# Edge-row normalisation: the statistics and scales of two edge groups computed together, and the boundary-row fix moved after the main finishing loop

A Trainium2 kernel in raw Bass, reviewed for correctness before it was run.

## The reference

~~~python
import numpy as np
import jax
import jax.numpy as jnp
def _softmax(x, axis=-1):
    return jax.nn.softmax(x, axis=axis)
def _gelu(x):
    return jax.nn.gelu(x, approximate=True)
def _silu(x):
    return jax.nn.silu(x)
def _sigmoid(x):
    return jax.nn.sigmoid(x)
def _layernorm(x, axis=-1, eps=1e-05):
    m = jnp.mean(x, axis=axis, keepdims=True)
    v = jnp.var(x, axis=axis, keepdims=True)
    return (x - m) / jnp.sqrt(v + eps)
def _scatter_add(tgt, idx, src, axis=0):
    return tgt.at[idx].add(src)
def _segment_sum(src, seg, n):
    return jax.ops.segment_sum(src, seg, n)
kernel_name = 'mk_gnn_resnorm_d1_gnn_r64_b99fca'
def setup_inputs(seed: int=0):
    np.random.seed(seed)
    _w = jnp.asarray
    def _rec_inputs():
        import jax
        import jax.numpy as jnp
        _gk = jax.random.key(seed)
        x = -0.000202 + 1 * jax.random.normal(jax.random.fold_in(_gk, 1), (100000, 128), jnp.float32)
        src = jax.random.randint(jax.random.fold_in(_gk, 2), (25000,), 0, 100000, jnp.int32)
        dst = jnp.minimum((100000 * jax.random.uniform(jax.random.fold_in(_gk, 3), (25000,)) ** 2.0).astype(jnp.int32), 99999)
        _o = jnp.argsort(dst, stable=True)
        src = src[_o]
        dst = dst[_o]
        edge_attr_128 = -5.16925e-05 + 1.00005 * jax.random.normal(jax.random.fold_in(_gk, 11), (25000, 128), jnp.float32)
        edge_weight1 = jax.random.uniform(jax.random.fold_in(_gk, 13), (25000, 1), jnp.float32, 0.0, 0.999999)
        return (x, src, dst, edge_attr_128, edge_weight1)
    x, src, dst, edge_attr_128, edge_weight1 = _rec_inputs()
    def _L0_gnn_setup():
        import jax, jax.numpy as jnp
        import numpy as np
        N_NODES = 50000
        N_EDGES = 12500
        IN_CH = 128
        OUT_CH = 128
        EDGE_DIM = 128
        key = jax.random.key(seed)
        ks = jax.random.split(key, 10)
        x = jax.random.normal(ks[0], (N_NODES, IN_CH), dtype=jnp.float32)
        edge_index = jax.random.randint(ks[1], (2, N_EDGES), 0, N_NODES, dtype=jnp.int64)
        edge_attr = jax.random.normal(ks[2], (N_EDGES, EDGE_DIM), dtype=jnp.float32)
        conf = jax.random.uniform(ks[3], (N_EDGES, 1), dtype=jnp.float32)
        d_in = IN_CH * 2 + EDGE_DIM
        s1 = 1.0 / np.sqrt(d_in)
        s2 = 1.0 / np.sqrt(OUT_CH)
        s3 = 1.0 / np.sqrt(OUT_CH + 1)
        W1 = jax.random.uniform(ks[4], (d_in, OUT_CH), jnp.float32, -s1, s1)
        b1 = jax.random.uniform(ks[5], (OUT_CH,), jnp.float32, -s1, s1)
        W2 = jax.random.uniform(ks[6], (OUT_CH, OUT_CH), jnp.float32, -s2, s2)
        b2 = jax.random.uniform(ks[7], (OUT_CH,), jnp.float32, -s2, s2)
        Wa = jax.random.uniform(ks[8], (OUT_CH + 1, 1), jnp.float32, -s3, s3)
        ba = jax.random.uniform(ks[9], (1,), jnp.float32, -s3, s3)
        return {'x': x, 'edge_index': edge_index, 'edge_attr': edge_attr, 'calibrated_vlm_conf': conf, 'W1': W1, 'b1': b1, 'W2': W2, 'b2': b2, 'Wa': Wa, 'ba': ba}
    _L0_gnn_all = _L0_gnn_setup()
    _L0_gnn_in = {k: v for k, v in _L0_gnn_all.items() if k in ('W1', 'b1', 'W2', 'b2', 'Wa', 'ba')}
    del _L0_gnn_all
    return {'x': x, 'src': src, 'dst': dst, 'edge_attr_128': edge_attr_128, 'edge_weight1': edge_weight1, 'L0_gnn_W1': _L0_gnn_in['W1'], 'L0_gnn_b1': _L0_gnn_in['b1'], 'L0_gnn_W2': _L0_gnn_in['W2'], 'L0_gnn_b2': _L0_gnn_in['b2'], 'L0_gnn_Wa': _L0_gnn_in['Wa'], 'L0_gnn_ba': _L0_gnn_in['ba']}
def reference(x, src, dst, edge_attr_128, edge_weight1, L0_gnn_W1, L0_gnn_b1, L0_gnn_W2, L0_gnn_b2, L0_gnn_Wa, L0_gnn_ba):
    import jax
    import jax.numpy as jnp
    def _L0_gnn_ref(x, edge_index, edge_attr, calibrated_vlm_conf, W1, b1, W2, b2, Wa, ba):
        import jax, jax.numpy as jnp
        import numpy as np
        N_NODES = 50000
        N_EDGES = 12500
        IN_CH = 128
        OUT_CH = 128
        EDGE_DIM = 128
        row, col = (edge_index[0], edge_index[1])
        src, tgt = (x[row], x[col])
        msg_input = jnp.concatenate([src, tgt, edge_attr], axis=-1)
        h = jax.nn.relu(msg_input @ W1 + b1)
        msg = h @ W2 + b2
        attn_input = jnp.concatenate([msg, calibrated_vlm_conf], axis=-1)
        attn_weight = jax.nn.sigmoid(attn_input @ Wa + ba)
        gated_msg = msg * attn_weight
        out = jax.ops.segment_sum(gated_msg, col, num_segments=x.shape[0])
        return out
    edge_index = jnp.stack([src, dst])
    x = _layernorm(x + _L0_gnn_ref(x, edge_index, edge_attr_128, edge_weight1, L0_gnn_W1, L0_gnn_b1, L0_gnn_W2, L0_gnn_b2, L0_gnn_Wa, L0_gnn_ba), axis=-1)
    return x
_drawn_inputs = setup_inputs
def setup_inputs(seed=0):
    import zlib
    import numpy as np
    out = dict(_drawn_inputs(seed))
    spreads = {}
    factors = {'edge_weight1': 8.0, 'L0_gnn_b1': 8.0, 'L0_gnn_b2': 3.398, 'L0_gnn_Wa': 8.0}
    for name, (base, spread) in spreads.items():
        noise = np.random.default_rng([zlib.crc32(name.encode()), seed]).standard_normal(out[name].shape)
        drawn = base * np.exp(spread * noise) if base else spread * noise
        out[name] = jnp.asarray(drawn.astype(out[name].dtype))
    for name, factor in factors.items():
        out[name] = (out[name] * factor).astype(out[name].dtype)
    return out
~~~

## The kernel before

This version passed the check below.

Parts that the change does not touch are left out, as marked.

~~~python
from contextlib import ExitStack
import concourse.bass as bass
from concourse import mybir
from concourse.alu_op_type import AluOpType as ALU
ACT = mybir.ActivationFunctionType
F32 = mybir.dt.float32
I32 = mybir.dt.int32
AX_X = mybir.AxisListType.X
P = 128
EPS = 1e-5
FAR = 1 << 20
G = 4
SETS = 4
SLOTS = 6
TRIO = 3
ROWS = 11
STATS = 6
def sizes(n_nodes, n_edges, f):
    tiles = -(-n_edges // P)
    assert tiles % G == 0 and f == P
    groups = tiles // G
    per_part = n_nodes // P
    chunks = per_part // ROWS
    rest = n_nodes - chunks * ROWS * P
    return tiles, groups, chunks * ROWS, chunks, rest
def build(nc, x, src, dstw, attr, conf, W1, b1, W2, b2, Wa, ba, out):
    N, F = x.shape
    T, GROUPS, PER, CHUNKS, REST = sizes(N, src.shape[0] * src.shape[1], F)
    REST_P = 32
    REST_R = REST // REST_P
    assert REST > 0 and REST % REST_P == 0
    ITERS = min(GROUPS // SETS, CHUNKS // SLOTS)
    LAST_GROUPS = range(ITERS * SETS, GROUPS)
    LAST_CHUNKS = CHUNKS - ITERS * SLOTS
    assert len(LAST_GROUPS) == SETS + 1 and TRIO < LAST_CHUNKS <= SLOTS
    QUARTERS = [
        dict(stats=(0, 1, 2), scale=0, late_before=(5,), late_store=(5,), load=1),
        dict(stats=(3,), norm=0, before=(0,), after=(1,), store=(0, 1)),
        dict(stats=(4, 5), scale=1, before=(2,), store=(2,), load=0),
        dict(norm=1, before=(3,), after=(4,), store=(3, 4)),
    ]
    LAST_QUARTERS = [
        dict(QUARTERS[0]),
        dict(stats=(3, 4), scale=1, norm=0, before=(0,), after=(1, 2), store=(0, 1, 2)),
        dict(norm=1, before=(3, 4), store=(3, 4), first=(0,)),
        dict(first=(1,)),
        dict(first=(2, 3)),
    ]
    ROOT = float(F) ** 0.5
    ACT_ROWS = 6
    BESIDE = 8
    ESTEPS = G
    SSTEPS = 13
    RSQRT_BITS = 0x5F3759DF
    with ExitStack() as ctx:
        def sb(name, shape, dt=F32):
            return ctx.enter_context(nc.sbuf_tensor(name, shape, dt))
        def psum(name, shape):
            return ctx.enter_context(nc.psum_tensor(name, shape, F32))
        def sem(name):
            return ctx.enter_context(nc.semaphore(name))
        def sems(name, n):
            return [sem(f"{name}{i}") for i in range(n)]
        ident = sb("ident", [P, P])
        w1 = sb("w1", [P, 3, F])
        b1_col = sb("b1_col", [P, 1])
        w2x = sb("w2x", [P, F + 1])
        b2x = sb("b2x", [1, F + 1])
        b2_col = sb("b2_col", [P, 1])
        wa_col = sb("wa_col", [P, 1])
# ... lines 71 to 73 left out
        dst_f = sb("dst_f", [P, T + 2])
        gather_idx = sb("gather_idx", [P, GROUPS, 2 * G], I32)
        keep = sb("keep", [P, T])
        is_head = sb("is_head", [P, T])
        row_idx = sb("row_idx", [P, T], I32)
        logit_lin = sb("logit_lin", [P, T])
        small = sb("small", [P, 16])
        fall_sum = sb("fall_sum", [P, 1])
        ones_all = sb("ones_all", [P, P])
        fell = sb("fell", [P, 1])
        head_len = sb("head_len", [P, 1])
        head_most = sb("head_most", [1, 2])
        head_count = sb("head_count", [1, 1], I32)
        unsorted = sb("unsorted", [1, 1], I32)
        fix_idx = sb("fix_idx", [P, 2], I32)
        idx_slot = sb("idx_slot", [P, SETS, 2 * G], I32)
        rows = sb("rows", [P, SETS, 2 * G, F])
        attr_in = sb("attr_in", [P, SETS, G, F])
        turned = sb("turned", [P, 2, 3, G * P])
        hid = sb("hid", [P, 2, G * P])
        weight = sb("weight", [P, G])
        gated = sb("gated", [P, SETS, G, F])
        acc = sb("acc", [P, 2, G, F])
        head = sb("head", [P, F])
        e_stats = sb("e_stats", [P, G, STATS])
        e_sc = sb("e_sc", [P, SETS, 8, G])
        stash = sb("stash", [P, T, F])
        early = stash[:].rearrange("p t f -> p (t f)")
        src_idx = early[:, 0:T].bitcast(I32)
        skip = early[:, 256:256 + T]
        falls = early[:, 512:512 + T + 1]
        w2_turned = early[:, 768:768 + P]
        ridx_slot = sb("ridx_slot", [P, SETS, G], I32)
        any_dst = sb("any_dst", [P, 1])
        any_later = sb("any_later", [P, 1])
        any_get = sb("any_get", [P, 1], I32)
        any_put = sb("any_put", [P, 1], I32)
        nodes = sb("nodes", [P, SLOTS, ROWS, F])
        n_stats = sb("n_stats", [P, TRIO * ROWS, STATS])
        n_sc = sb("n_sc", [P, 2, 8, TRIO * ROWS])
        rest_in = sb("rest_in", [REST_P, REST_R, F])
        rest_stats = sb("rest_stats", [REST_P, REST_R, STATS])
        rest_sc = sb("rest_sc", [REST_P, 8, REST_R])
        fix_out = sb("fix_out", [P, F])
        fix_rows = sb("fix_rows", [P, F])
        match = sb("match", [P, P])
        upper = sb("upper", [P, P])
        r_stats = sb("r_stats", [P, STATS])
        r_sc = sb("r_sc", [P, 8, 1])
        messages = nc.dram_tensor("messages", (P, T, F), F32, kind="Internal").ap()
        sums_by_node = nc.dram_tensor("sums_by_node", (N, F), F32, kind="Internal").ap()
# ... lines 125 to 138 left out
        prep = sem("prep")
        idx_ready = sems("idx_ready", SETS)
        gathered = sems("gathered", SETS)
        attr_landed = sems("attr_landed", SETS)
        turned_ps_ready = sem("turned_ps_ready")
        turned_ready = sem("turned_ready")
        hid_ps_ready = sem("hid_ps_ready")
        hid_ready = sem("hid_ready")
        msg_ready = sem("msg_ready")
        weight_ready = sem("weight_ready")
        gated_ready = sem("gated_ready")
        head_step = sem("head_step")
        head_groups_ready = sem("head_groups_ready")
        edge_step = sem("edge_step")
        src_free = sems("src_free", SETS)
        rows_free = sems("rows_free", SETS)
        x_landed = sems("x_landed", SLOTS)
        node_stat = sem("node_stat")
        node_step = sem("node_step")
        scale_ready = sems("scale_ready", 2)
        act_normed = sems("act_normed", SLOTS)
        dve_normed = sems("dve_normed", SLOTS)
        stored = sems("stored", SLOTS)
        rest_landed = sem("rest_landed")
        rest_normed = sem("rest_normed")
        rest_stored = sem("rest_stored")
        e_stat = sem("e_stat")
        e_scale = sems("e_scale", SETS)
        final_step = sem("final_step")
        rest_step = sem("rest_step")
        rest_scale = sem("rest_scale")
        fix_step = sem("fix_step")
        ridx_ready = sems("ridx_ready", SETS)
        out_ready = sems("out_ready", SETS)
        scattered = sems("scattered", SETS)
        fix_idx_ready = sem("fix_idx_ready")
        fix_gathered = sem("fix_gathered")
        first_ps = sem("first_ps")
        match_ready = sem("match_ready")
        tails_ps = sem("tails_ps")
        fix_ready = sem("fix_ready")
        fix_scattered = sem("fix_scattered")
        saved = sems("saved", SETS)
        fall_ready = sem("fall_ready")
        fall_ps = sem("fall_ps")
        flag_ready = sem("flag_ready")
        any_start = sem("any_start")
        any_zeroed = sem("any_zeroed")
        any_cleared = sem("any_cleared")
        any_loaded = sem("any_loaded")
        any_dst_ready = sem("any_dst_ready")
        any_dst_ps = sem("any_dst_ps")
# ... lines 191 to 202 left out
        block = ctx.enter_context(nc.Block())
        def wait(eng, semaphore, value):
            if not (isinstance(value, int) and value <= 0):
                eng.wait_ge(semaphore, value)
        def slots_in(it, slots):
            return [u for u in slots if not isinstance(it, int) or it * SLOTS + u < CHUNKS]
        def half(h):
            return range(h * TRIO, (h + 1) * TRIO)
        def every_quarter(eng, quarter):
            for s in range(SETS):
                quarter(0, s, **QUARTERS[s])
            with eng.Fori(1, ITERS) as it:
                for s in range(SETS):
                    quarter(it, s, **QUARTERS[s])
            for g in LAST_GROUPS:
                quarter(g // SETS, g % SETS, **LAST_QUARTERS[g - LAST_GROUPS[0]])
        def more(it, s, ahead):
            return not isinstance(it, int) or it * SETS + s + ahead < GROUPS
        attr_rows = attr.rearrange("(p t) f -> p t f", p=P)
        x_main = x[0:PER * P].rearrange("(p r) f -> p r f", p=P)
        out_main = out[0:PER * P].rearrange("(p r) f -> p r f", p=P)
        def chunk_of(view, c):
            return view[:, bass.ds(c * ROWS, ROWS), :]
        def tiles_of(t, g, n=G):
            return t[:, bass.ds(g * G, n)]
        @block.sync
        def _(sp):
# ... lines 230 to 243 left out
            for s in range(SETS):
                sp.dma_start(attr_in[:, s], tiles_of(attr_rows, s)).then_inc(attr_landed[s], 16)
            for u in half(0):
                sp.dma_start(nodes[:, u], chunk_of(x_main, u)).then_inc(x_landed[u], 16)
# ... lines 248 to 255 left out
            def load_attr(g, s):
                sp.dma_start(attr_in[:, s], tiles_of(attr_rows, g)).then_inc(attr_landed[s], 16)
            def store_nodes(c, u, it):
                sp.wait_ge(act_normed[u], it + 1)
# ... lines 260 to 262 left out
            def save_messages(it, s):
                with sp.If(is_unsorted > 0):
                    sp.wait_ge(gated_ready, G * (it * SETS + s + 1))
                    sp.dma_start(tiles_of(messages, it * SETS + s), gated[:, s]).then_inc(saved[s], 16)
                with sp.Else():
                    sp.sem_inc(saved[s], 16)
            def quarter(it, s, load=None, late_store=(), store=(), **_):
                if more(it, s, SETS):
                    sp.wait_ge(turned_ps_ready, 3 * (it * SETS + s + 1))
# ... lines 272 to 275 left out
                def load_slots(some):
                    for u in some:
                        wait(sp, stored[u], 16 * to)
                        load_nodes(to * SLOTS + u, u)
                load_slots(ahead[:-1])
# ... lines 281 to 287 left out
            def sort_out(sp):
# ... lines 289 to 294 left out
                sp.dma_start(sums_by_node[PER * P:N, :].rearrange("(p r) f -> p r f", p=REST_P),
                             nodes[0:REST_P, SLOTS - 1, 0:REST_R, :]).then_inc(any_cleared, 16)
                with sp.Fori(1, T + 1) as nth:
                    sp.wait_ge(any_start, nth)
# ... lines 299 to 304 left out
        def _(pool):
# ... lines 306 to 315 left out
            def gather(nth, s):
# ... lines 317 to 319 left out
                for j in range(2 * G):
                    if j == G:
                        pool.wait_ge(pool_const, 7)
                        pool.wait_ge(rows_free[s], nth)
                    pool.indirect_dma_start(
                        out=rows[:, s, j, :], out_offset=None, in_=x[:, :],
# ... lines 326 to 340 left out
            for u in range(SLOTS):
                pool.wait_ge(stored[u], 16 * len(range(u, CHUNKS, SLOTS)))
            pool.wait_ge(rest_stored, 16)
            def scatter(nth, s):
                pool.wait_ge(pool_const, 7)
                pool.wait_ge(out_ready[s], nth)
                pool.wait_ge(ridx_ready[s], nth)
                for j in range(G):
                    pool.indirect_dma_start(
                        out=out[:, :], out_offset=bass.IndirectOffsetOnAxis(ap=ridx_slot[:, s, j:j + 1], axis=0),
                        in_=nodes[:, s, j, :], in_offset=None, bounds_check=N - 1, oob_is_err=False,
                    ).then_inc(scattered[s], 16)
            with pool.Fori(1, GROUPS // SETS + 1) as nth:
                for s in range(SETS):
# ... lines 355 to 362 left out
            for s in range(SETS):
                pool.wait_ge(scattered[s], 16 * G * len(range(s, GROUPS, SETS)))
            pool.wait_ge(fix_scattered, 16)
            def get(to, table, idx, semaphore):
                pool.indirect_dma_start(
                    out=to, out_offset=None, in_=table[:, :],
                    in_offset=bass.IndirectOffsetOnAxis(ap=idx, axis=0)).then_inc(semaphore, 16)
            def put(table, idx, rows_, semaphore):
                pool.indirect_dma_start(
                    out=table[:, :], out_offset=bass.IndirectOffsetOnAxis(ap=idx, axis=0),
                    in_=rows_, in_offset=None, bounds_check=N - 1, oob_is_err=False).then_inc(semaphore, 16)
            def sort_out():
                for s in range(SETS):
                    pool.wait_ge(saved[s], 16 * len(range(s, GROUPS, SETS)))
                pool.sem_inc(any_start, 1)
                pool.wait_ge(any_cleared, 16 * (CHUNKS + 1))
                with pool.Fori(1, T + 1) as nth:
                    pool.wait_ge(pool_const, 7)
                    pool.wait_ge(any_same_ready, nth)
# ... lines 382 to 386 left out
                    pool.sem_inc(any_start, 1)
                with pool.Fori(1, T + 1) as nth:
                    pool.wait_ge(pool_const, 7)
                    pool.wait_ge(all_idx_ready, nth)
# ... lines 391 to 396 left out
            pool.wait_ge(flag_ready, 1)
            with pool.If(pool.value_load(unsorted[0:1, 0:1], min_val=0, max_val=1) > 0):
                sort_out()
            pool.nop()
        @block.scalar
        def _(act):
            def turn(it, s):
                g = it * SETS + s
                for c in range(3):
                    act.wait_ge(turned_ps_ready, 3 * g + c + 1)
                    if c == 0:
                        wait(act, hid_ps_ready, g - 1)
                    act.activation(turned[:, s % 2, c], turn_ps[:, c], ACT.Copy).then_inc(turned_ready, 1)
            def relu(it, s):
                g = it * SETS + s
                act.wait_ge(hid_ps_ready, g + 1)
                wait(act, msg_ready, g - 1)
                act.activation(hid[:, s % 2], hid_ps[:], ACT.Relu, bias=b1_col[:, 0:1]).then_inc(hid_ready, 1)
            def gates(it, s):
                g = it * SETS + s
                act.wait_ge(msg_ready, g + 1)
                wait(act, gated_ready, G * g)
                act.activation(weight[:].rearrange("p (a b) -> p a b", a=2), msg_ps[:, :, F:512:256],
                               ACT.Sigmoid).then_inc(weight_ready, 1)
                act.wait_ge(weight_ready, g + 1)
                act.wait_ge(rows_free[s], it + 1)
                wait(act, saved[s], 16 * it)
                for j in range(G):
                    act.activation(gated[:, s, j, :], msg(j)[:, 0:F], ACT.Copy,
                                   scale=weight[:, j:j + 1]).then_inc(gated_ready, 1)
            def norm(it, u):
                h = u // TRIO
                act.wait_ge(scale_ready[h], 2 * (it + 1))
                for r in range(ACT_ROWS):
                    k = (u % TRIO) * ROWS + r
                    last = act.activation(nodes[:, u, r, :], nodes[:, u, r, :], ACT.Identity,
                                          scale=n_sc[:, h, 6, k:k + 1], bias=n_sc[:, h, 7, k:k + 1])
                last.then_inc(act_normed[u], 1)
            def finish(it, s):
                g = it * SETS + s
                wait(act, scattered[s], 16 * G * it)
                act.wait_ge(e_scale[s], 2 * (it + 1))
                for j in range(G):
                    last = act.activation(nodes[:, s, j, :], stash[:, bass.ds(g * G + j, 1), :].rearrange("p u f -> p (u f)"),
                                          ACT.Identity, scale=e_sc[:, s, 6, j:j + 1], bias=e_sc[:, s, 7, j:j + 1])
                last.then_inc(out_ready[s], 1)
            def quarter(it, s, late_before=(), before=(), after=(), first=(), **_):
                relu(it, s)
                if more(it, s, 1):
                    turn(it + (s + 1) // SETS, (s + 1) % SETS)
                for u in late_before:
                    if not isinstance(it, int) or it:
                        norm(it - 1, u)
                for u in slots_in(it, before):
                    norm(it, u)
                gates(it, s)
                for u in slots_in(it, after):
                    norm(it, u)
                finish_first(first)
            def finish_first(some):
                for s in some:
                    act.wait_ge(stored[s], 16 * len(range(s, CHUNKS, SLOTS)))
                    finish(0, s)
            act.wait_ge(consts_in, 16 * 8)
            turn(0, 0)
            every_quarter(act, quarter)
            with act.Fori(1, GROUPS // SETS) as it:
                for s in range(SETS):
                    finish(it, s)
            for g in range(GROUPS // SETS * SETS, GROUPS):
                finish(g // SETS, g % SETS)
        @block.tensor
        def _(pe):
# ... lines 470 to 479 left out
            def turn(it, s):
                g = it * SETS + s
                pe.wait_ge(gathered[s], 16 * 2 * G * (it + 1))
                pe.wait_ge(attr_landed[s], 16 * (it + 1))
                wait(pe, turned_ready, 3 * g)
                for c in range(3):
                    for j in range(G):
                        tile = attr_in[:, s, j, :] if c == 2 else rows[:, s, c * G + j, :]
                        last = pe.transpose(turn_ps[:, c, j * P:(j + 1) * P], tile, ident[:])
                        if (c, j) == (1, 0):
                            last.then_inc(src_free[s], 1)
                    last.then_inc(turned_ps_ready, 1)
            def quarter(it, s, **_):
                g = it * SETS + s
                pe.wait_ge(turned_ready, 3 * g + 3)
                wait(pe, hid_ready, g)
                for c in range(3):
                    last = pe.matmul(hid_ps[:], w1[:, c, :], turned[:, s % 2, c, :], start=(c == 0), stop=(c == 2))
                last.then_inc(hid_ps_ready, 1)
                if more(it, s, 1):
                    turn(it + (s + 1) // SETS, (s + 1) % SETS)
                pe.wait_ge(hid_ready, g + 1)
                wait(pe, gated_ready, G * g)
                for j in range(G):
                    pe.matmul(msg(j), hid[:, s % 2, j * P:(j + 1) * P], w2x[:], start=True, stop=False)
                    pe.matmul(msg(j), ones_all[0:1, :], b2x[:], start=False, stop=False)
                    last = pe.matmul(msg(j)[:, F:F + 1], ident[:], logit_lin[:, bass.ds(g * G + j, 1)],
                                     start=False, stop=True)
                last.then_inc(msg_ready, 1)
            turn(0, 0)
            pe.wait_ge(w2_ready, 2)
            pe.wait_ge(lin_ready, 1)
            every_quarter(pe, quarter)
            pe.wait_ge(prep, 1)
            pe.matmul(misc_ps[:, 0:P], dst_f[:, 1:2].to_broadcast([P, P]), ident[:], start=True,
                      stop=True).then_inc(first_ps, 1)
            pe.wait_ge(match_ready, 1)
            lg = LAST_GROUPS[-1]
            pe.wait_ge(edge_step, ESTEPS * (lg + 1))
            pe.matmul(misc_ps[:, 0:P], match[:], acc[:, lg % 2, G - 1, :], start=True,
# ... lines 520 to 534 left out
        def _(dve):
# ... lines 536 to 588 left out
            settle()
            dve.tensor_copy(fix_idx[:, 0:1], first).then_inc(fix_idx_ready, 1)
            dve.wait_ge(consts_in, 16 * 8)
            dve.tensor_scalar(logit_lin[:], logit_lin[:], wa_conf[:, 0:1], None, ALU.mult).then_inc(lin_ready, 1)
            dve.wait_ge(w2_in_ps, 1)
            dve.tensor_copy(w2_turned[:], misc_ps[:, 0:P]).then_inc(w2_turned_ok, 1)
# ... lines 595 to 598 left out
            dve.wait_ge(pool_const, 7)
            def scales(st, sc, sem_, base, final):
                mean_e, m2_e, mean_o, m2_o = (st[:, :, k] for k in (1, 2, 4, 5))
                mean2, apart, v, y, a = (sc[:, k] for k in range(5))
                n = [0]
                def then(ins, wait=True):
                    n[0] += 1
                    ins.then_inc(sem_, 1)
                    if wait:
                        dve.wait_ge(sem_, base + n[0])
                then(dve.tensor_tensor(mean2, mean_e, mean_o, ALU.add), False)
# ... lines 610 to 621 left out
                unit = -ROOT * (3 / 8) * (9 / 128)
                dve.tensor_scalar(sc[:, 6], y, unit, None, ALU.mult).then_inc(final, 1)
                dve.scalar_tensor_tensor(sc[:, 7], mean2, -0.5 * unit, y, ALU.mult, ALU.mult).then_inc(final, 1)
                assert n[0] == SSTEPS
            def stat_rows(it, slots):
                return [(stat_row, it, u, r) for u in slots_in(it, slots) for r in range(ROWS)]
            def norm_rows(it, slots):
                return [(norm_row, it, u, r) for u in slots_in(it, slots) for r in range(ACT_ROWS, ROWS)]
            def do(some):
                for row, it, u, r in some:
                    row(it, u, r)
            def stat_row(it, u, r):
                if r == 0:
                    dve.wait_ge(x_landed[u], 16 * (it + 1))
                ins = dve.bn_stats(n_stats[:, (u % TRIO) * ROWS + r, :], nodes[:, u, r, :])
                if r == ROWS - 1:
                    ins.then_inc(node_stat, 1)
            def norm_row(it, u, r):
                h = u // TRIO
                if r == ACT_ROWS:
                    dve.wait_ge(scale_ready[h], 2 * (it + 1))
                k = (u % TRIO) * ROWS + r
                ins = dve.tensor_scalar(nodes[:, u, r, :], nodes[:, u, r, :], n_sc[:, h, 6, k:k + 1],
                                        n_sc[:, h, 7, k:k + 1], ALU.mult, ALU.add)
                if r == ROWS - 1:
                    ins.then_inc(dve_normed[u], 1)
            def node_scales(it, h):
                n = len(slots_in(it, half(h)))
                before = min(CHUNKS, it * SLOTS + h * TRIO) if isinstance(it, int) else it * SLOTS + h * TRIO
                dve.wait_ge(node_stat, before + n)
                scales(n_stats[:, 0:n * ROWS], n_sc[:, h, :, 0:n * ROWS], node_step, SSTEPS * (2 * it + h),
                       scale_ready[h])
            def next_indices(it, s):
                dve.wait_ge(gathered[s], 16 * 2 * G * (it + 1))
                dve.tensor_copy(idx_slot[:, s], gather_idx[:, bass.ds((it + 1) * SETS + s, 1), :]
                                .rearrange("p u j -> p (u j)")).then_inc(idx_ready[s], 1)
            def heads(it, s):
                for j in range(G):
                    t = (it * SETS + s) * G + j
                    dve.wait_ge(gated_ready, t + 1)
                    wait(dve, head_step, t)
                    dve.scalar_tensor_tensor(head[:], gated[:, s, j, :], is_head[:, bass.ds(t, 1)],
                                             head[:], ALU.mult, ALU.add).then_inc(head_step, 1)
            dve.wait_ge(head_groups_ready, 1)
            head_groups = dve.value_load(head_count[0:1, 0:1], min_val=SETS, max_val=GROUPS)
            def sums(it, s, rows_beside):
                g = it * SETS + s
                base = ESTEPS * g
                b = s % 2
                if isinstance(it, int) and it == 0:
                    heads(it, s)
                else:
                    with dve.If(head_groups > g):
                        heads(it, s)
                wait(dve, edge_step, base)
                for j in range(G):
                    t = g * G + j
                    prev_acc = acc[:, b, j - 1, :] if j else acc[:, 1 - b, G - 1, :]
                    dve.wait_ge(gated_ready, t + 1)
                    if j:
                        dve.wait_ge(edge_step, base + j)
                    dve.scalar_tensor_tensor(acc[:, b, j, :], prev_acc, keep[:, bass.ds(t, 1)],
                                             gated[:, s, j, :], ALU.mult, ALU.add).then_inc(edge_step, 1)
                    do(rows_beside[len(rows_beside) * j // G:len(rows_beside) * (j + 1) // G])
                dve.wait_ge(edge_step, base + G)
                dve.tensor_tensor(tiles_of(stash, g), acc[:, b], rows[:, s, G:2 * G, :], ALU.add
                                  ).then_inc(rows_free[s], 1)
            def finish(it, s):
                g = it * SETS + s
                wait(dve, scattered[s], 16 * G * it)
                dve.tensor_copy(ridx_slot[:, s], tiles_of(row_idx, g)).then_inc(ridx_ready[s], 1)
                dve.wait_ge(rows_free[s], it + 2)
                for j in range(G):
                    last = dve.bn_stats(e_stats[:, j, :], stash[:, bass.ds(g * G + j, 1), :].rearrange("p u f -> p (u f)"))
                last.then_inc(e_stat, 1)
                dve.wait_ge(e_stat, g + 1)
                wait(dve, out_ready[s], it)
                scales(e_stats[:], e_sc[:, s], final_step, SSTEPS * g, e_scale[s])
            def last_nodes():
                dve.wait_ge(rest_landed, 16)
                for r in range(REST_R):
                    last = dve.bn_stats(rest_stats[:, r, :], rest_in[:, r, :])
                last.then_inc(rest_step, 1)
                dve.wait_ge(rest_step, 1)
                scales(rest_stats[:], rest_sc[:], rest_step, 1, rest_scale)
                dve.wait_ge(rest_scale, 2)
                for r in range(REST_R):
                    last = dve.tensor_scalar(rest_in[:, r, :], rest_in[:, r, :], rest_sc[:, 6, r:r + 1],
                                             rest_sc[:, 7, r:r + 1], ALU.mult, ALU.add)
                last.then_inc(rest_normed, 1)
            def quarter(it, s, stats=(), scale=None, norm=None, first=(), **_):
                if more(it, s, SETS):
                    next_indices(it, s)
                rows_ = (norm_rows(it, half(norm)) if norm is not None else []) + stat_rows(it, stats)
                group = it * SETS + s
                if isinstance(group, int) and group == 0:
                    do(rows_)
                else:
                    beside = BESIDE if len(rows_) > BESIDE else len(rows_)
                    do(rows_[:len(rows_) - beside])
                    sums(*((it, s - 1) if s else (it - 1, SETS - 1)), rows_[len(rows_) - beside:])
                if scale is not None:
                    node_scales(it, scale)
                for k in first:
                    finish(0, k)
            last_nodes()
            every_quarter(dve, quarter)
            sums(LAST_GROUPS[-1] // SETS, LAST_GROUPS[-1] % SETS, [])
            dve.wait_ge(first_ps, 1)
            dve.tensor_scalar(match[:], misc_ps[:, 0:P], last_, None, ALU.is_equal).then_inc(fix_step, 1)
            dve.wait_ge(fix_step, 1)
            dve.tensor_tensor(match[:], match[:], upper[:], ALU.mult).then_inc(match_ready, 1)
            dve.wait_ge(fix_gathered, 16)
            dve.wait_ge(head_step, head_groups * G)
            dve.tensor_tensor(fix_rows[:], fix_rows[:], head[:], ALU.add).then_inc(fix_step, 1)
            dve.wait_ge(fix_step, 2)
            dve.wait_ge(tails_ps, 1)
            dve.tensor_tensor(fix_rows[:], fix_rows[:], misc_ps[:, 0:P], ALU.add).then_inc(fix_step, 1)
            dve.wait_ge(fix_step, 3)
            dve.bn_stats(r_stats[:, :], fix_rows[:, :]).then_inc(rest_step, 1)
            dve.wait_ge(rest_step, SSTEPS + 2)
            scales(r_stats[:].rearrange("p (u k) -> p u k", u=1), r_sc[:], rest_step, SSTEPS + 2, rest_scale)
            dve.wait_ge(rest_scale, 4)
            dve.tensor_scalar(fix_out[:], fix_rows[:], r_sc[:, 6, :], r_sc[:, 7, :],
                              ALU.mult, ALU.add).then_inc(fix_ready, 1)
            with dve.Fori(1, GROUPS // SETS) as it:
                for s in range(SETS):
                    finish(it, s)
            for g in range(GROUPS // SETS * SETS, GROUPS):
                finish(g // SETS, g % SETS)
            def sort_out():
                dve.wait_ge(any_start, 1)
                dve.memset(nodes[:, SLOTS - 1], 0.0).then_inc(any_zeroed, 1)
                with dve.Fori(1, T + 1) as nth:
                    dve.wait_ge(any_start, nth)
                    dst_of = dst_f[:, bass.ds(nth, 1)]
                    dve.tensor_copy(any_dst[:], dst_of).then_inc(any_dst_ready, 1)
                    dve.tensor_scalar(any_get[:], dst_of, float(N - 1), None, ALU.min).then_inc(any_same_step, 1)
                    dve.wait_ge(any_dst_ready, nth)
                    dve.wait_ge(any_dst_ps, nth)
                    dve.tensor_scalar(match[:], misc_ps[:, 0:P], any_dst[:, 0:1], None, ALU.is_equal
                                      ).then_inc(any_same_step, 1)
                    dve.wait_ge(any_same_step, nth * 5 - 3)
                    dve.tensor_tensor(fix_out[:], match[:], upper[:], ALU.mult).then_inc(any_same_step, 1)
                    dve.wait_ge(any_same_step, nth * 5 - 2)
                    dve.tensor_reduce(any_later[:], fix_out[:], AX_X, ALU.add).then_inc(any_same_step, 1)
                    dve.wait_ge(any_same_step, nth * 5 - 1)
                    dve.scalar_tensor_tensor(any_put[:], any_later[:], float(FAR), any_dst[:], ALU.mult, ALU.add
                                             ).then_inc(any_same_step, 1)
                    dve.wait_ge(any_same_step, nth * 5)
                    dve.tensor_copy(row_idx[:, bass.ds(nth - 1, 1)], any_put[:]).then_inc(any_same_ready, 1)
                    dve.wait_ge(any_got, nth * 16)
                    dve.wait_ge(any_sum_ps, nth)
                    dve.tensor_tensor(rows[:, 0, 1, :], rows[:, 0, 0, :], hid_ps[:, 0:P], ALU.add).then_inc(any_new, 1)
                dve.wait_ge(any_start, T + 1)
                with dve.Fori(1, T + 1) as nth:
                    dve.tensor_scalar(any_get[:], dst_f[:, bass.ds(nth, 1)], float(N - 1), None, ALU.min
                                      ).then_inc(all_step, 1)
                    dve.wait_ge(all_step, nth * (SSTEPS + 3) - (SSTEPS + 2))
                    dve.tensor_copy(any_put[:], row_idx[:, bass.ds(nth - 1, 1)]).then_inc(all_idx_ready, 1)
                    dve.wait_ge(all_got, nth * 32)
                    dve.tensor_tensor(rows[:, 0, 2, :], rows[:, 0, 0, :], rows[:, 0, 1, :], ALU.add).then_inc(all_step, 1)
                    dve.wait_ge(all_step, nth * (SSTEPS + 3) - (SSTEPS + 1))
                    dve.bn_stats(r_stats[:], rows[:, 0, 2, :]).then_inc(all_step, 1)
                    dve.wait_ge(all_step, nth * (SSTEPS + 3) - SSTEPS)
                    scales(r_stats[:].rearrange("p (u k) -> p u k", u=1), r_sc[:], all_step,
                           nth * (SSTEPS + 3) - SSTEPS, all_scale)
                    dve.wait_ge(all_scale, nth * 2)
                    dve.tensor_scalar(rows[:, 0, 3, :], rows[:, 0, 2, :], r_sc[:, 6, :], r_sc[:, 7, :],
                                      ALU.mult, ALU.add).then_inc(all_ready, 1)
                    dve.wait_ge(all_written, nth * 16)
            dve.wait_ge(flag_ready, 1)
            with dve.If(dve.value_load(unsorted[0:1, 0:1], min_val=0, max_val=1) > 0):
                sort_out()
            dve.engine_nop()
def kernel(x, src, dst, edge_attr_128, edge_weight1, L0_gnn_W1, L0_gnn_b1, L0_gnn_W2, L0_gnn_b2, L0_gnn_Wa,
           L0_gnn_ba):
    import numpy as np
    import concourse.bacc as bacc
    from concourse.bass_utils import run_bass_kernel_spmd
    N, F = x.shape
    E = src.shape[0]
    T = -(-E // (P * G)) * G
# ... lines 805 to 818 left out
    args = [nc.dram_tensor(n, a.shape, mybir.dt.from_np(a.dtype), kind="ExternalInput").ap()
            for n, a in arrays.items()]
    out = nc.dram_tensor("out", (N, F), F32, kind="ExternalOutput").ap()
# ... lines 822 to 825 left out
~~~

## The change

The vector engine now finishes edge groups in pairs: it takes `bn_stats` for up to eight tiles into one `e_stats` buffer and runs the `scales` chain once per pair, so the 13-step dependent sequence is paid about half as often. `e_sc` is re-laid out so that the scalar engine still finds its group's scale and bias, and one `e_scale` semaphore serves each pair. The first iteration's scales are still computed during the last quarters. The fix of rows that straddle partitions moves behind the finishing loop so that the scatters can start earlier, and the single left-over group is finished last.

~~~diff
--- before.py
+++ after.py
@@ -31,9 +31,9 @@
     assert REST > 0 and REST % REST_P == 0
     ITERS = min(GROUPS // SETS, CHUNKS // SLOTS)
     LAST_GROUPS = range(ITERS * SETS, GROUPS)
     LAST_CHUNKS = CHUNKS - ITERS * SLOTS
-    assert len(LAST_GROUPS) == SETS + 1 and TRIO < LAST_CHUNKS <= SLOTS
+    assert len(LAST_GROUPS) == SETS + 1 and GROUPS % SETS == 1 and TRIO < LAST_CHUNKS <= SLOTS
     QUARTERS = [
         dict(stats=(0, 1, 2), scale=0, late_before=(5,), late_store=(5,), load=1),
         dict(stats=(3,), norm=0, before=(0,), after=(1,), store=(0, 1)),
         dict(stats=(4, 5), scale=1, before=(2,), store=(2,), load=0),
@@ -41,10 +41,10 @@
     ]
     LAST_QUARTERS = [
         dict(QUARTERS[0]),
         dict(stats=(3, 4), scale=1, norm=0, before=(0,), after=(1, 2), store=(0, 1, 2)),
-        dict(norm=1, before=(3, 4), store=(3, 4), first=(0,)),
-        dict(first=(1,)),
+        dict(norm=1, before=(3, 4), store=(3, 4), first_scales=0),
+        dict(first_scales=1, first=(0, 1)),
         dict(first=(2, 3)),
     ]
     ROOT = float(F) ** 0.5
     ACT_ROWS = 6
@@ -94,10 +94,10 @@
         weight = sb("weight", [P, G])
         gated = sb("gated", [P, SETS, G, F])
         acc = sb("acc", [P, 2, G, F])
         head = sb("head", [P, F])
-        e_stats = sb("e_stats", [P, G, STATS])
-        e_sc = sb("e_sc", [P, SETS, 8, G])
+        e_stats = sb("e_stats", [P, 2, G, STATS])
+        e_sc = sb("e_sc", [P, SETS // 2, 8, 2, G])
         stash = sb("stash", [P, T, F])
         early = stash[:].rearrange("p t f -> p (t f)")
         src_idx = early[:, 0:T].bitcast(I32)
         skip = early[:, 256:256 + T]
@@ -162,9 +162,9 @@
         rest_landed = sem("rest_landed")
         rest_normed = sem("rest_normed")
         rest_stored = sem("rest_stored")
         e_stat = sem("e_stat")
-        e_scale = sems("e_scale", SETS)
+        e_scale = sems("e_scale", SETS // 2)
         final_step = sem("final_step")
         rest_step = sem("rest_step")
         rest_scale = sem("rest_scale")
         fix_step = sem("fix_step")
@@ -434,12 +434,13 @@
                 last.then_inc(act_normed[u], 1)
             def finish(it, s):
                 g = it * SETS + s
                 wait(act, scattered[s], 16 * G * it)
-                act.wait_ge(e_scale[s], 2 * (it + 1))
+                act.wait_ge(e_scale[s // 2], 2 * (it + 1))
                 for j in range(G):
                     last = act.activation(nodes[:, s, j, :], stash[:, bass.ds(g * G + j, 1), :].rearrange("p u f -> p (u f)"),
-                                          ACT.Identity, scale=e_sc[:, s, 6, j:j + 1], bias=e_sc[:, s, 7, j:j + 1])
+                                          ACT.Identity, scale=e_sc[:, s // 2, 6, s % 2, j:j + 1],
+                                          bias=e_sc[:, s // 2, 7, s % 2, j:j + 1])
                 last.then_inc(out_ready[s], 1)
             def quarter(it, s, late_before=(), before=(), after=(), first=(), **_):
                 relu(it, s)
                 if more(it, s, 1):
@@ -685,19 +686,24 @@
                     do(rows_beside[len(rows_beside) * j // G:len(rows_beside) * (j + 1) // G])
                 dve.wait_ge(edge_step, base + G)
                 dve.tensor_tensor(tiles_of(stash, g), acc[:, b], rows[:, s, G:2 * G, :], ALU.add
                                   ).then_inc(rows_free[s], 1)
-            def finish(it, s):
-                g = it * SETS + s
-                wait(dve, scattered[s], 16 * G * it)
-                dve.tensor_copy(ridx_slot[:, s], tiles_of(row_idx, g)).then_inc(ridx_ready[s], 1)
-                dve.wait_ge(rows_free[s], it + 2)
-                for j in range(G):
-                    last = dve.bn_stats(e_stats[:, j, :], stash[:, bass.ds(g * G + j, 1), :].rearrange("p u f -> p (u f)"))
+            def finish(it, pair, n=2):
+                slots = range(2 * pair, 2 * pair + n)
+                for k, s in enumerate(slots):
+                    wait(dve, scattered[s], 16 * G * it)
+                    dve.tensor_copy(ridx_slot[:, s], tiles_of(row_idx, it * SETS + s)).then_inc(ridx_ready[s], 1)
+                    dve.wait_ge(rows_free[s], it + 2)
+                    for j in range(G):
+                        tile = stash[:, bass.ds((it * SETS + s) * G + j, 1), :].rearrange("p u f -> p (u f)")
+                        last = dve.bn_stats(e_stats[:, k, j, :], tile)
                 last.then_inc(e_stat, 1)
-                dve.wait_ge(e_stat, g + 1)
-                wait(dve, out_ready[s], it)
-                scales(e_stats[:], e_sc[:, s], final_step, SSTEPS * g, e_scale[s])
+                dve.wait_ge(e_stat, 2 * it + pair + 1)
+                for s in slots:
+                    wait(dve, out_ready[s], it)
+                scales(e_stats[:, 0:n].rearrange("p k g w -> p (k g) w"),
+                       e_sc[:, pair, :, 0:n].rearrange("p w k g -> p w (k g)"), final_step,
+                       SSTEPS * (2 * it + pair), e_scale[pair])
             def last_nodes():
                 dve.wait_ge(rest_landed, 16)
                 for r in range(REST_R):
                     last = dve.bn_stats(rest_stats[:, r, :], rest_in[:, r, :])
@@ -708,9 +714,9 @@
                 for r in range(REST_R):
                     last = dve.tensor_scalar(rest_in[:, r, :], rest_in[:, r, :], rest_sc[:, 6, r:r + 1],
                                              rest_sc[:, 7, r:r + 1], ALU.mult, ALU.add)
                 last.then_inc(rest_normed, 1)
-            def quarter(it, s, stats=(), scale=None, norm=None, first=(), **_):
+            def quarter(it, s, stats=(), scale=None, norm=None, first_scales=None, **_):
                 if more(it, s, SETS):
                     next_indices(it, s)
                 rows_ = (norm_rows(it, half(norm)) if norm is not None else []) + stat_rows(it, stats)
                 group = it * SETS + s
@@ -721,13 +727,16 @@
                     do(rows_[:len(rows_) - beside])
                     sums(*((it, s - 1) if s else (it - 1, SETS - 1)), rows_[len(rows_) - beside:])
                 if scale is not None:
                     node_scales(it, scale)
-                for k in first:
-                    finish(0, k)
+                if first_scales is not None:
+                    finish(0, first_scales)
             last_nodes()
             every_quarter(dve, quarter)
             sums(LAST_GROUPS[-1] // SETS, LAST_GROUPS[-1] % SETS, [])
+            with dve.Fori(1, GROUPS // SETS) as it:
+                for pair in range(SETS // 2):
+                    finish(it, pair)
             dve.wait_ge(first_ps, 1)
             dve.tensor_scalar(match[:], misc_ps[:, 0:P], last_, None, ALU.is_equal).then_inc(fix_step, 1)
             dve.wait_ge(fix_step, 1)
             dve.tensor_tensor(match[:], match[:], upper[:], ALU.mult).then_inc(match_ready, 1)
@@ -743,13 +752,9 @@
             scales(r_stats[:].rearrange("p (u k) -> p u k", u=1), r_sc[:], rest_step, SSTEPS + 2, rest_scale)
             dve.wait_ge(rest_scale, 4)
             dve.tensor_scalar(fix_out[:], fix_rows[:], r_sc[:, 6, :], r_sc[:, 7, :],
                               ALU.mult, ALU.add).then_inc(fix_ready, 1)
-            with dve.Fori(1, GROUPS // SETS) as it:
-                for s in range(SETS):
-                    finish(it, s)
-            for g in range(GROUPS // SETS * SETS, GROUPS):
-                finish(g // SETS, g % SETS)
+            finish(GROUPS // SETS, 0, GROUPS % SETS)
             def sort_out():
                 dve.wait_ge(any_start, 1)
                 dve.memset(nodes[:, SLOTS - 1], 0.0).then_inc(any_zeroed, 1)
                 with dve.Fori(1, T + 1) as nth:
~~~

## The check

The check is the build for the chip, then a run in the instruction-level simulator with its race detector on. The run must end, and the outputs must be finite and agree with the reference within bounds. The ways it can end:

A. it passes
B. a data race: two accesses to the same memory (SBUF, PSUM or DRAM) that nothing orders, a PSUM bank conflict among them
C. a semaphore race: a wait that different increments can meet, or an increment or clear that is not ordered with a wait and can change what the wait sees
D. deadlock or hang: instructions wait on each other for ever, whether the build finds the cycle, the simulator stops, or the run times out
E. NaN or inf turns up in an output or on the way
F. wrong values: finite, but they differ from the reference by more than the check allows
G. a read of memory that was never written or still holds another tile's data, or an access out of bounds
H. the build refuses the kernel: no space, an operand or instruction that the hardware rules do not allow, or a check of the builder such as low-precision accumulation
I. the chip stops the program with an error

## The review, before the run

Sizes: T = 196, GROUPS = 49, CHUNKS = 71, ITERS = 11. LAST_GROUPS is 44..48 and GROUPS % SETS = 1, so both asserts hold.

**Coverage.** The vector engine runs `finish(0, 0)` in quarter (11,2) and `finish(0, 1)` in quarter (11,3). It then runs pairs 0 and 1 for it = 1..11, then `finish(12, 0, 1)`. That is 24 full pairs and one single, or 49 groups. The scalar engine finishes (0,0) and (0,1) in (11,3), (0,2) and (0,3) in (12,0), then it = 1..11, then (12,0). The orders match.

**Semaphore counts.**
- `e_stat` rises once per call. The waits are `2 * it + pair + 1`, ending at 25 after 25 calls.
- `final_step` rises 13 per call. The base `SSTEPS * (2 * it + pair)` equals 13 times the earlier calls, 312 for the last.
- `e_scale[0]` reaches 26 and `e_scale[1]` reaches 24. The scalar engine waits for `2 * (it + 1)`, at most 26 and 24.
- `rows_free[s]` at `it + 2` is the old condition. The last call needs 14 on slot 0, which `sums(12, 0)` supplies before the loop.

**e_sc reuse.** The vector engine writes pair p again only after `wait(dve, out_ready[s], it)` for every slot it will write. `out_ready[s]` follows the scalar engine's last read of that slot.

The single call waits on slot 0 only and writes `0:1` of the pair dimension. A scalar read of slot 1 from iteration 11 may still be running, but it touches other bytes.

In that window `e_scale[0]` may pass 24 while the scalar engine has yet to wait for 24 for slot 1. All its increments come from one in-order engine, so the 24th is always the same one. `gated_ready` already overshoots its waiters in the same way.

**e_stats reuse.** All writes and reads are on the vector engine. `scales` waits on its own later steps, which depend on the reads of `st`, before the next `bn_stats` starts. Only the last `bn_stats` increments, as in the old code.

**ridx_slot and nodes.** The vector engine waits for `scattered[s]` at `64 * it` before it copies the indices. The scalar engine waits for the same value before it writes `nodes[:, s]`. `finish_first` still waits for every store of the slot, and slots 0 and 1 are now touched no earlier than before.

**Deadlock.** Pair `it` needs the scatters of `it - 1` for both slots. Those need the pair's previous vector and scalar work. No scatter waits on the other half of its own current pair. The it = 0 calls skip the waits on `scattered` and `out_ready`.

**Moved fix block.** The old order needed `fix_gathered` before `finish(1, ...)`, so the gather must precede the scatter loop on the pool engine. The fix scatter must follow the `stored` waits. No hidden lines lie between those waits and the `Fori`, so its `fix_ready` wait must fall in lines 355 to 362. The most natural place is after the loop, where the block and the new vector order agree. This is the least visible place and deserves the least trust.

`acc`, `head`, `misc_ps` and `match` are not touched by the finishing loop. The `rest_step` and `rest_scale` counts are unchanged.

**Shapes.** `e_stats` merges (k g) with steps 24 and 6, and 24 = 4·6. `e_sc` merges steps 4 and 1, and 4 = 4·1, also when n = 1. Column k·G + j is what the scalar engine reads as `s % 2, j`.

**Space.** `e_stats` grows by 96 bytes per partition and `e_sc` keeps its size. The total is about 204 KB per partition. The Trainium skill's SBUF page gives about 208 KiB usable, so it fits. Two semaphores are saved.

**Keywords.** `first_scales=0` is tested with `is not None`. The other visible `quarter` functions swallow it through `**_`.

**Numerics.** The arithmetic per element is the same as before.

Chances: A 0.91, B 0.025, C 0.015, D 0.025, E 0.003, F 0.01, G 0.002, H 0.01, I 0.0.
Forecast: A

## The result

The version passed the check.

## Which parts matter

Each of these was run through the same check:

- the change without its part at lines 35 to 35 (from `assert len(LAST_GROUPS) == SETS + 1 and TRIO < LAST_CHUNKS <= SLOTS`) of the kernel before: passed the check
- the change without its part at lines 166 to 441 (from `e_scale = sems("e_scale", SETS)`) of the kernel before: was refused by the build ("AssertionError: activation bias must be a scalar (free_size=1), got 4 /   line 218, in every_quarter: quarter(g // SETS, g % SETS, **LAST_QUARTERS[g - LAST_GROUPS[0]]) /   line 455, in quarter: finish_first(first)")
- the change without its part at lines 689 to 699 (from `def finish(it, s):`) of the kernel before: was refused by the build ("AssertionError: bn_stats output free size must be 6, got 24 /   line 729, in _: every_quarter(dve, quarter) /   line 218, in every_quarter: quarter(g // SETS, g % SETS, **LAST_QUARTERS[g - LAST_GROUPS[0]])")

## Why

With the 196 edge tiles that the review counts, `GROUPS` is 49 and `ITERS` is 11. The vector engine's calls are `finish(0, 0)` and `finish(0, 1)` in the last quarters, two calls for each of `it` = 1..11, and `finish(GROUPS // SETS, 0, GROUPS % SETS)`. That is 24 pairs and one single, which covers 49 groups in 25 calls.

**Counts.** Three numberings changed together to count pairs.
- `e_stat` gets one increment per call, from the last `bn_stats`. It is awaited at `2 * it + pair + 1`, and reaches 25 on the last call.
- `final_step` gets 13 increments per call, pinned by `assert n[0] == SSTEPS`. Its base is `SSTEPS * (2 * it + pair)`, 312 for the last call, which equals 24 earlier calls of 13.
- `e_scale[pair]` gets two per call. It ends at 26 and 24, and the scalar engine asks for `2 * (it + 1)`, at most 26 and 24.

Keeping the old `e_stat` wait at `g + 1` with `g` the pair's first group would have asked for 3 at `it` = 0, pair 1, when only 2 increments had been issued, and the vector engine would have stopped there (not run).

**`e_sc` in reuse.** The scalar engine reads `e_sc[:, s // 2, 6, s % 2, j:j + 1]` and the matching bias, then increments `out_ready[s]`. Before `scales` writes a pair again, the vector engine runs `wait(dve, out_ready[s], it)` for each slot it will write. The earlier wait on `scattered[s]` at `16 * G * it` already implies this, because pool scatters a slot only after `pool.wait_ge(out_ready[s], nth)`. Two chains therefore protect the buffer. The single call writes only `0:1` of the pair dimension, so a scalar read of slot 1 touches other bytes.

**Coupling inside a pair.** The first slot's scales now wait for the second slot's statistics, and so for the second slot's scatter of the trip before. Its indices and the scales behind it come from the previous trip's call for the same pair, which stands earlier in the vector engine's order. No cycle closes. For `it` = 0 the `wait` helper drops the waits on `scattered` and `out_ready`.

**The first trip.** `finish(0, 0)` stands in quarter (11,2) and `finish(0, 1)` in (11,3). The scalar engine finishes slots 0 and 1 in (11,3), and 2 and 3 in (12,0). Each set of scales is produced in the same quarter as its use or an earlier one, and `finish_first` still waits for all stores of a slot.

**The moved fix.** The finishing loop now precedes the fix in vector-engine code, and the single group follows it. The fix waits on `first_ps`, `fix_gathered`, `head_step` and `tails_ps`, and on the vector engine's own steps. The old order ran the fix before any finish with `it` ≥ 1, and it passed, so none of these waits needs the later scatters. Had pool awaited `fix_ready` before its scatter loop, the new order would have hung: the loop's scatters would never start, and the finishing loop waits for them. The pass rules that out.

**What the partial runs decide.** Two partial versions were refused by the build. The old scalar reads gave "activation bias must be a scalar (free_size=1), got 4", and the old vector `finish` gave "bn_stats output free size must be 6, got 24". They show that layout and consumers had to move together. They say nothing of the semaphores, because the build stopped first.

Leaving out the new assertion still passed. It adds no condition: `len(LAST_GROUPS) == SETS + 1` makes `GROUPS` equal `ITERS * SETS + SETS + 1`, so the remainder is always 1.

No run isolates the `out_ready` waits, the `e_stat` and `final_step` bases or the moved fix. The place of the pool engine's fix scatter is left out above.

## On a chip

The pass does not measure whether pairing saves time. The Trainium skill's VectorE page reports that a vector read straight after a vector write, with no semaphore between them, can see stale data on the chip; here one increment on the last `bn_stats` stands for up to eight of them. That rests on in-order completion. The skill's description of the VectorE queue as strict FIFO fits this but does not state it, and no chip run is shown.

## The review in hindsight

The forecast was right. The deciding steps were the counts, "The waits are `2 * it + pair + 1`, ending at 25 after 25 calls" with the base of 312, and the check that the single call's write and a late scalar read of slot 1 "touches other bytes". The moved fix was rightly named as the least visible place, and the review argued from the old order's pass that its gather must precede the scatter loop.

One sentence is loose: "No scatter waits on the other half of its own current pair." A scatter of the first slot waits on `out_ready`, which follows `e_scale[pair]`, and that follows both slots' statistics. The conclusion stands, because the scatters that those statistics wait for are of the trip before.

Two smaller points were not drawn out. The `scattered[s]` wait already implies the `out_ready[s]` wait. The new assertion follows from the old one, which fits its removal passing.

## What to carry to other kernels

When per-group work is batched into pairs, recount every semaphore base in the new unit over all calls, including calls made early and the odd one at the end. A shared completion makes the first member wait for the second, so follow that new edge back through every engine and check that it closes no cycle. Move a buffer's layout and all its readers and writers together: in the runs here the build refused both versions that mixed old and new layouts by operand size, and such refusals tell nothing about ordering.
